# A change to a kernel

A Trainium2 kernel in Tile for eight cores. Each change is traced through the code before it is run; then its result is given, and at the end why.

## The inputs

From the reference program:

~~~python
kernel_name = 'mk_adj_seq_d1_adj_r2_a7f8b7'
~~~

The reference program's inputs, by name, type and shape, before any split over the cores:

~~~text
x: bfloat16 [8, 1024, 256]
adj: bfloat16 [8, 1024, 1024]
L0_gnn_Wq: bfloat16 [256, 256]
L0_gnn_bq: bfloat16 [256]
L0_gnn_Wk: bfloat16 [256, 256]
L0_gnn_bk: bfloat16 [256]
L0_gnn_Wv: bfloat16 [256, 256]
L0_gnn_bv: bfloat16 [256]
L0_gnn_Wo: bfloat16 [256, 256]
L0_gnn_bo: bfloat16 [256]
L0_gnn_gamma: bfloat16 [256]
L0_gnn_beta: bfloat16 [256]
~~~

## The kernel

This version passes the check below.

~~~python
import math
import concourse.bass as bass
from concourse import mybir
from concourse.libnrt import ArmIdentity, PhysicalAddress, get_dma_mask_from_physical
from concourse.masks import make_identity
BF = mybir.dt.bfloat16
F32 = mybir.dt.float32
AF = mybir.ActivationFunctionType
OP = mybir.AluOpType
N, D, H, DK = 1024, 256, 8, 32
NT = N // 128
CH = [(0, 2), (2, 2), (4, 2), (6, 1), (7, 1)]
SCALE = 1.0 / math.sqrt(DK)
LOGICAL = [ArmIdentity(k, n=128).logical for k in range(128)]
def input_shard_spec():
    b = ("core_a", "core_b", "hbm")
    return {"x": (b, None, None), "adj": (b, None, None)}
def kernel(tc, ins, outs):
    nc = tc.nc
    x, adj, out = ins["x"][:, :, :], ins["adj"][:, :, :], outs[0][:, :, :]
    W = {k: ins["L0_gnn_W" + k][:, :] for k in "qkvo"}
    B = {k: ins["L0_gnn_b" + k][:] for k in "qkvo"}
    with (
        tc.tile_pool(name="const", bufs=1) as cp,
        tc.tile_pool(name="work", bufs=6) as wp,
        tc.tile_pool(name="small", bufs=4) as sp,
        tc.tile_pool(name="ps_s", bufs=3, space=bass.MemoryType.PSUM) as ps_s,
        tc.tile_pool(name="ps_o", bufs=1, space=bass.MemoryType.PSUM) as ps_o,
        tc.tile_pool(name="ps_m", bufs=1, space=bass.MemoryType.PSUM) as ps_m,
    ):
        ident = cp.tile([128, 128], BF, name="ident")
        make_identity(nc, ident[:])
        xr = x[0].rearrange("(p t) d -> p t d", t=NT)
        ar = adj[0].rearrange("(p t) k -> p t k", t=NT)
        xs = [cp.tile([128, 2, D], BF, name=f"xs{i}") for i in range(4)]
        wn = {k: cp.tile([128, 2, D], BF, name=f"wn_{k}") for k in "qkvo"}
        adjn = [cp.tile([128, nt, N], BF, name=f"adjn{c}") for c, (_, nt) in enumerate(CH)]
        bqk = cp.tile([4, 128], BF, name="bqk")
        bv2 = cp.tile([2, 128], BF, name="bv2")
        bo = cp.tile([1, D], BF, name="bo")
        gb = cp.tile([128, 2, D], BF, name="gb")
        def load_x(eng, i):
            eng.dma_start(xs[i][:], xr[:, 2 * i : 2 * i + 2, :])
        def load_w(eng, k):
            eng.dma_start(wn[k][:], W[k].rearrange("(a p) d -> p a d", p=128))
        def load_adj(eng, c):
            t0, nt = CH[c]
            eng.dma_start(adjn[c][:], ar[:, t0 : t0 + nt, :])
        load_x(nc.sync, 0)
        nc.scalar.dma_start(wn["k"][:, 0, :], W["k"][0:128, :])
        nc.sync.dma_start(wn["q"][:, 0, :], W["q"][0:128, :])
        nc.scalar.dma_start(bqk[0:2, :], B["q"].rearrange("(g p) -> g p", p=128))
        nc.scalar.dma_start(bqk[2:4, :], B["k"].rearrange("(g p) -> g p", p=128))
        load_x(nc.sync, 1)
        load_x(nc.sync, 2)
        load_x(nc.sync, 3)
        load_w(nc.sync, "v")
        load_adj(nc.sync, 0)
        nc.sync.dma_start(wn["k"][:, 1, :], W["k"][128:256, :])
        nc.sync.dma_start(wn["q"][:, 1, :], W["q"][128:256, :])
        load_adj(nc.sync, 1)
        load_w(nc.sync, "o")
        nc.sync.dma_start(bv2[:], B["v"].rearrange("(g p) -> g p", p=128))
        nc.sync.dma_start(bo[:], B["o"].unsqueeze(0))
        nc.sync.dma_start(gb[:, 0, :], ins["L0_gnn_gamma"][:].unsqueeze(0).to_broadcast([128, D]))
        nc.sync.dma_start(gb[:, 1, :], ins["L0_gnn_beta"][:].unsqueeze(0).to_broadcast([128, D]))
        for c in range(2, len(CH)):
            load_adj(nc.sync, c)
        one = cp.tile([128, 128], BF, name="one")
        nc.vector.memset(one[:], 1.0)
        mhalf = cp.tile([128, 2], F32, name="mhalf")
        nc.vector.memset(mhalf[:], -0.5)
        warm = sp.tile([128, 1], F32, name="warm")
        nc.scalar.activation(warm[:], mhalf[:, 0:1], AF.Exp)
        wT = {k: cp.tile([128, 2, D], BF, name=f"wT_{k}") for k in "qkvo"}
        xT = cp.tile([128, 2, N], BF, name="xT")
        qT = cp.tile([128, 2, N], BF, name="qT")
        kT = cp.tile([128, 2, N], BF, name="kT")
        v_sb = cp.tile([128, NT, H, DK + 1], BF, name="v_sb")
        nc.vector.memset(v_sb[:, :, :, DK : DK + 1], 1.0)
        adjT = [cp.tile([128, NT, nt, 128], BF, name=f"adjT{c}") for c, (_, nt) in enumerate(CH)]
        bT = cp.tile([128, 4], F32, name="bT")
        bvT = cp.tile([128, 2], BF, name="bvT")
        brow = cp.tile([1, D], BF, name="brow")
        onat = [cp.tile([128, nt, 2, 128], BF, name=f"onat{c}") for c, (_, nt) in enumerate(CH)]
        oT = [cp.tile([128, 2, nt * 128], BF, name=f"oT{c}") for c, (_, nt) in enumerate(CH)]
        ysb = [cp.tile([128, nt, D], BF, name=f"ysb{c}") for c, (_, nt) in enumerate(CH)]
        recv = [cp.tile([128, 8, nt * D], BF, name=f"recv{c}") for c, (_, nt) in enumerate(CH)]
        outv = out.rearrange("r (p t) d -> p r t d", t=NT)
        S_, V_ = nc.scalar, nc.vector
        LAST = len(CH) - 1
        fins = {}
        def ps(pool, shape, dt):
            if pool == "s":
                return ps_s.tile(shape, dt, name="s_ps", tag="s")
            if pool == "o":
                return ps_o.tile(shape, dt, name="o_ps", tag="o")
            return ps_m.tile(shape, dt, name="m_ps", tag="m")
        def evict(eng, dst, src, bias=None):
            if eng is nc.scalar:
                if bias is None:
                    nc.scalar.copy(dst, src)
                else:
                    nc.scalar.activation(dst, src, AF.Identity, bias=bias)
            elif bias is None:
                nc.vector.tensor_copy(dst, src)
            else:
                nc.vector.tensor_scalar(dst, src, bias, None, op0=OP.add)
        def w_mm(pt, k, gs):
            for a in range(2):
                for n, g in enumerate(gs):
                    nc.tensor.transpose(
                        pt[:, a, n * 128 : (n + 1) * 128], wn[k][:, g, a * 128 : (a + 1) * 128], ident[:]
                    )
        def x_mm(pt, i):
            for a in range(2):
                for j in range(2):
                    nc.tensor.transpose(
                        pt[:, a, j * 128 : (j + 1) * 128], xs[i][:, j, a * 128 : (a + 1) * 128], ident[:]
                    )
        def proj_mm(pp, k, g, i):
            for a in range(2):
                nc.tensor.matmul(
                    pp, wT[k][:, a, g * 128 : (g + 1) * 128], xT[:, a, i * 256 : (i + 1) * 256], start=(a == 0), stop=(a == 1)
                )
        def w_step(k, pool="m"):
            pt = ps(pool, [128, 2, 256], BF)
            w_mm(pt, k, [0, 1])
            return lambda: evict(V_, wT[k][:], pt[:])
        def wkq1_step():
            pt = ps("m", [128, 2, 2, 128], BF)
            w_mm(pt[:, 0], "k", [1])
            w_mm(pt[:, 1], "q", [1])
            def ev():
                evict(V_, wT["k"][:, :, 128:256], pt[:, 0])
                evict(V_, wT["q"][:, :, 128:256], pt[:, 1])
            return ev
        def p_step(k, g, pairs, pool="m"):
            pp = ps(pool, [128, len(pairs) * 256], F32)
            for n, i in enumerate(pairs):
                proj_mm(pp[:, n * 256 : (n + 1) * 256], k, g, i)
            dst = (kT if k == "k" else qT)[:, g, pairs[0] * 256 : (pairs[-1] + 1) * 256]
            col = (2 if k == "k" else 0) + g
            return lambda: evict(V_, dst, pp[:], bias=bT[:, col : col + 1])
        def v_step(i, pool="m"):
            pp = ps(pool, [128, 2, D], F32)
            for j in range(2):
                for a in range(2):
                    nc.tensor.matmul(
                        pp[:, j, :], xT[:, a, (2 * i + j) * 128 : (2 * i + j + 1) * 128], wT["v"][:, a, :],
                        start=(a == 0), stop=(a == 1),
                    )
            return lambda: evict(
                V_, v_sb[:, 2 * i : 2 * i + 2, :, 0:DK], pp[:].rearrange("p t (h d) -> p t h d", h=H)
            )
        def brow_step():
            pt = ps("m", [128, 2], BF)
            nc.tensor.transpose(pt[:], bv2[:], ident[0:2, 0:2])
            nc.vector.tensor_copy(bvT[:], pt[:])
            pb = ps("m", [1, D], F32)
            for a in range(2):
                nc.tensor.matmul(pb[:], bvT[:, a : a + 1], wT["o"][:, a, :], start=(a == 0), stop=False)
            nc.tensor.matmul(pb[:], one[0:1, 0:1], bo[:], start=False, stop=True)
            return lambda: evict(V_, brow[:], pb[:])
        def adj_step(c, hf, pool="m"):
            nt = CH[c][1]
            nj = 8 // nt
            pt = ps(pool, [128, nj, nt, 128], BF)
            src = adjn[c][:].rearrange("p t (k j) -> p t j k", j=NT)
            for j in range(nj):
                for t in range(nt):
                    nc.tensor.transpose(pt[:, j, t, :], src[:, t, hf * nj + j, :], ident[:])
            return lambda: nc.vector.tensor_scalar(
                adjT[c][:, hf * nj : hf * nj + nj, :, :], pt[:], 1e-8, None, op0=OP.max
            )
        def o_step(c, gs, pool="m"):
            nt = CH[c][1]
            pt = ps(pool, [128, len(gs), nt, 128], BF)
            for n, g in enumerate(gs):
                for t in range(nt):
                    nc.tensor.transpose(pt[:, n, t, :], onat[c][:, t, g, :], ident[:])
            return lambda: evict(
                V_, oT[c][:, gs[0] : gs[-1] + 1, :], pt[:].rearrange("p g t q -> p g (t q)")
            )
        pys = {}
        def y_res(c, pool="m"):
            t0, nt = CH[c]
            py = pys[c] = ps(pool, [128, nt, D], F32)
            for t in range(nt):
                tt = t0 + t
                nc.tensor.matmul(py[:, t, :], ident[:], xs[tt // 2][:, tt % 2, :], start=(t == 0), stop=False,
                                 skip_group_check=True)
                nc.tensor.matmul(py[:, t, :], one[0:1, 0:128], brow[:], start=False, stop=False, skip_group_check=True)
        def y_proj(c, gs):
            nt = CH[c][1]
            for t in range(nt):
                for g in gs:
                    nc.tensor.matmul(
                        pys[c][:, t, :], oT[c][:, g, t * 128 : (t + 1) * 128], wT["o"][:, g, :],
                        start=False, stop=(g == 1), skip_group_check=True,
                    )
        def y_ln(c):
            nt = CH[c][1]
            py = pys[c]
            st = sp.tile([128, nt, 6], F32, name="st")
            mv = sp.tile([128, nt, 2], F32, name="mv")
            rs = sp.tile([128, nt], F32, name="rs")
            z = sp.tile([128, nt, D], F32, name="z")
            for t in range(nt):
                nc.vector.bn_stats(st[:, t, :], py[:, t, :])
            for t in range(nt):
                nc.vector.bn_aggr(mv[:, t, :], st[:, t, :])
            nc.vector.tensor_scalar(rs[:], mv[:, :, 1], 1e-5, None, op0=OP.add)
            nc.gpsimd.tensor_tensor(rs[:], rs[:], mhalf[:, 0:nt], op=OP.pow)
            for t in range(nt):
                nc.vector.scalar_tensor_tensor(
                    z[:, t, :], py[:, t, :], mv[:, t, 0:1], gb[:, 0, :], op0=OP.subtract, op1=OP.mult
                )
            def fin():
                for t in range(nt):
                    nc.vector.scalar_tensor_tensor(
                        ysb[c][:, t, :], z[:, t, :], rs[:, t : t + 1], gb[:, 1, :], op0=OP.mult, op1=OP.add
                    )
            fins[c] = fin
        with tc.collective(
            replica_groups=[list(range(8))], shared_outs=[r[:] for r in recv], sems=len(CH)
        ) as cc:
            def exchange(c):
                t0, nt = CH[c]
                for arm in tc.SwitchCoreId([mybir.EngineType.Pool, mybir.EngineType.SP], n=128):
                    me = arm.logical % 8
                    base = int(arm) // 8 * 8
                    zero = next(PhysicalAddress.from_phys(k) for k in range(base, base + 8) if LOGICAL[k] % 8 == 0)
                    if me:
                        cc.remote_dma(
                            recv[c][:, me, :],
                            ysb[c][:].rearrange("p t d -> p (t d)"),
                            remote_sem=cc.sems[c],
                            pid=zero.pnc,
                            routing_id=zero.rid,
                            dma_engine_mask=get_dma_mask_from_physical(arm.pa.phys, zero.phys),
                        )
                    else:
                        total = sum(
                            bin(get_dma_mask_from_physical(k, zero.phys)).count("1")
                            for k in range(base, base + 8)
                            if k != zero.phys
                        )
                        if c == 0:
                            cc.wait_entry_barrier(synchronizes=[recv[0][:]])
                        cc.wait_inc(cc.sems[c], total, acquire=[recv[c][:]])
                        nc.sync.dma_start(outv[:, 0, t0 : t0 + nt, :], ysb[c][:])
                        nc.sync.dma_start(
                            outv[:, 1:8, t0 : t0 + nt, :],
                            recv[c][:, 1:8, :].rearrange("p r (t d) -> p r t d", t=nt),
                        )
            bats = []
            for c, (t0, nt) in enumerate(CH):
                for g in range(2):
                    nb = 2 * nt
                    bats += [(c, g, i, nb) for i in range(nb)]
            n = len(bats)
            sps, pes, pms, ops = {}, {}, {}, {}
            fill = [None]
            def score(b):
                c, g, i, nb = bats[b]
                t0, nt = CH[c]
                nk = NT // nb
                s = [ps("s", [128, 2, nk, nt * 128], F32) for _ in range(2)]
                for k2 in range(nk):
                    kt = i * nk + k2
                    for h in range(4):
                        r = h * DK
                        nc.tensor.matmul(
                            s[h // 2][:, h % 2, k2, :],
                            kT[r : r + DK, g, kt * 128 : (kt + 1) * 128],
                            qT[r : r + DK, g, t0 * 128 : (t0 + nt) * 128],
                            start=True,
                            stop=True,
                        )
                sps[b] = s
            def soft(b):
                pes[b] = wp.tile([128, 4, 512], BF, name="pe")
                s = sps.pop(b)
                for pr in range(2):
                    nc.scalar.activation(
                        pes[b][:, 2 * pr : 2 * pr + 2, :],
                        s[pr][:].rearrange("p h k q -> p h (k q)"),
                        AF.Exp,
                        scale=SCALE,
                    )
            def mask(b, eng, lo, hi):
                c, g, i, nb = bats[b]
                nt = CH[c][1]
                nk = NT // nb
                if b not in pms:
                    pms[b] = wp.tile([128, 4, nk, nt * 128], BF, name="pm")
                eng.tensor_tensor(
                    pms[b][:, lo:hi].rearrange("p h k q -> p h (k q)"),
                    pes[b][:, lo:hi, :],
                    adjT[c][:, i * nk : (i + 1) * nk, :, :]
                    .rearrange("p k t q -> p (k t q)")
                    .unsqueeze(1)
                    .to_broadcast([128, hi - lo, 512]),
                    op=OP.mult,
                )
            def pv(b):
                c, g, i, nb = bats[b]
                nt = CH[c][1]
                nk = NT // nb
                if i == 0:
                    full = ps("o", [128, 512], F32)
                    ops[c, g] = full[:, 0 : nt * 4 * (DK + 1)].rearrange("p (t h d) -> p t h d", t=nt, h=4)
                    fill[0] = full
                o, pm = ops[c, g], pms[b]
                for h in range(4):
                    for k2 in range(nk):
                        kt = i * nk + k2
                        for t in range(nt):
                            nc.tensor.matmul(
                                o[:, t, h, :],
                                pm[:, h, k2, t * 128 : (t + 1) * 128],
                                v_sb[:, kt, g * 4 + h, :],
                                start=(i == 0 and k2 == 0 and h == 0 and t == 0),
                                stop=(i == nb - 1 and k2 == nk - 1 and h == 3 and t == nt - 1),
                                skip_group_check=True,
                            )
                if b > 3:
                    for _ in range(5):
                        nc.tensor.matmul(
                            fill[0][:, 384:512], ident[:], ident[:], start=False, stop=False, skip_group_check=True
                        )
            def norm(b):
                c, g, i, nb = bats[b]
                nt = CH[c][1]
                if i == nb - 1:
                    o = ops[c, g]
                    rc = sp.tile([128, nt, 4, 1], F32, name="rc")
                    nc.vector.reciprocal(rc[:], o[:, :, :, DK : DK + 1])
                    nc.vector.tensor_tensor(
                        onat[c][:, :, g, :].rearrange("p t (h d) -> p t h d", h=4),
                        o[:, :, :, 0:DK],
                        rc[:].to_broadcast([128, nt, 4, DK]),
                        op=OP.mult,
                    )
            ET = mybir.EngineType
            with tc.manual_schedule(engines={ET.PE, ET.DVE, ET.Activation, ET.Pool}):
                wu = ps("m", [128, 512], F32)
                for _ in range(16):
                    nc.tensor.matmul(wu[:, 0:128], one[:], one[:], start=True, stop=True)
                wk0 = ps("s", [128, 2, 128], BF)
                w_mm(wk0, "k", [0])
                evict(V_, wT["k"][:, :, 0:128], wk0[:])
                x0 = ps("s", [128, 2, 256], BF)
                x_mm(x0, 0)
                evict(S_, xT[:, :, 0:256], x0[:])
                wq0 = ps("s", [128, 2, 128], BF)
                w_mm(wq0, "q", [0])
                evict(V_, wT["q"][:, :, 0:128], wq0[:])
                x1 = ps("o", [128, 2, 256], BF)
                x_mm(x1, 1)
                bp = ps("m", [128, 4], BF)
                nc.tensor.transpose(bp[:], bqk[:], ident[0:4, 0:4])
                nc.vector.tensor_copy(bT[:], bp[:])
                kp = ps("s", [128, 256], F32)
                proj_mm(kp[:], "k", 0, 0)
                qp = ps("s", [128, 256], F32)
                proj_mm(qp[:], "q", 0, 0)
                evict(V_, kT[:, 0, 0:256], kp[:], bias=bT[:, 2:3])
                evict(S_, qT[:, 0, 0:256], qp[:], bias=bT[:, 0:1])
                evict(V_, xT[:, :, 256:512], x1[:])
                x2 = ps("s", [128, 2, 2, 512], BF)
                x_mm(x2[:, 0, :, 0:256], 2)
                x_mm(x2[:, 0, :, 256:512], 3)
                evict(V_, xT[:, :, 512:1024], x2[:, 0, :, 0:512])
                score(0)
                p_step("k", 0, [1])()
                w_mm(x2[:, 1, :, 0:256], "v", [0, 1])
                evict(V_, wT["v"][:], x2[:, 1, :, 0:256])
                A, C = {}, {}
                A[0] = [lambda: p_step("k", 0, [2, 3], "o")]
                C[0] = [lambda: adj_step(0, 0)]
                A[1] = [lambda: v_step(0, "o"), wkq1_step]
                C[1] = [lambda: adj_step(0, 1, "o")]
                A[2] = [lambda: p_step("k", 1, [0, 1]), lambda: p_step("q", 1, [0, 1], "o")]
                C[2] = [lambda: v_step(1)]
                A[3] = [lambda: v_step(2, "o"), lambda: p_step("k", 1, [2, 3])]
                C[3] = [lambda: v_step(3, "o")]
                A[4] = [lambda: p_step("q", 0, [1])]
                A[5] = [lambda: adj_step(1, 0)]
                A[6] = [lambda: adj_step(1, 1)]
                A[7] = [lambda: w_step("o")]
                C[7] = [brow_step]
                A[8] = [lambda: p_step("q", 0, [2, 3])]
                C[8] = [lambda: p_step("q", 1, [2, 3])]
                PV = {4: [0, 1], 5: [2, 3], 6: [4]}
                nxt = 5
                for w in range(7, n + 2):
                    PV[w] = []
                    while nxt <= w - 2 and nxt < n and len(PV[w]) < 2:
                        PV[w].append(nxt)
                        nxt += 1
                def put(d, w, f):
                    d.setdefault(w, []).append(f)
                D1, D2 = {}, {}
                f = 0
                for c, (t0, nt) in enumerate(CH):
                    nb = 2 * nt
                    if c > 1:
                        put(A, f - (3 if c == LAST else 2), lambda c=c: adj_step(c, 0))
                        if nt == 2:
                            put(A, f - 1, lambda c=c: adj_step(c, 1))
                    e = f + 2 * nb + 1
                    if c < LAST - 1:
                        put(C, e + 1, lambda c=c: put(D1, e_of[c] + 2, o_step(c, [0, 1])))
                        put(C, e + 2, lambda c=c: y_res(c))
                        put(C, e + 3, lambda c=c: y_proj(c, [0, 1]))
                        put(D2, e + 4, lambda c=c: y_ln(c))
                        put(D2, e + 5, lambda c=c: (fins[c](), exchange(c)))
                    f += 2 * nb
                e_of = {}
                f = 0
                for c, (t0, nt) in enumerate(CH):
                    e_of[c] = f + 4 * nt + 1
                    f += 4 * nt
                def dmask(b):
                    if b < n - 1:
                        mask(b, nc.vector, 2 if pool2(b) else 1, 4)
                    else:
                        mask(b, nc.vector, 2, 4)
                def pool2(b):
                    return b % 2 == 1 and 4 < b < n - 3
                for w in range(n):
                    soft(w)
                    evs = [fn() for fn in A.get(w, [])]
                    for fn in D1.get(w, []):
                        fn()
                    if evs:
                        evs.pop(0)()
                    if w:
                        dmask(w - 1)
                    for e in evs:
                        e()
                    for fn in D2.get(w, []):
                        fn()
                    pvs = PV.get(w, [])
                    for b in pvs[:1]:
                        pv(b)
                        norm(b)
                    if w + 1 < n:
                        score(w + 1)
                    for fn in C.get(w, []):
                        e = fn()
                        if e:
                            e()
                    for b in pvs[1:]:
                        pv(b)
                        norm(b)
                    if w < n - 1:
                        mask(w, nc.gpsimd, 0, 2 if pool2(w) else 1)
                p, l = LAST - 1, LAST
                o_step(p, [0, 1], "s")()
                y_res(p, "s")
                y_res(l)
                y_proj(p, [0, 1])
                mask(n - 1, nc.vector, 0, 2)
                dmask(n - 2)
                pv(n - 2)
                mask(n - 1, nc.vector, 2, 4)
                o_step(l, [0], "s")()
                pv(n - 1)
                y_proj(l, [0])
                norm(n - 1)
                y_ln(p)
                o_step(l, [1], "s")()
                y_proj(l, [1])
                fins[p]()
                exchange(p)
                y_ln(l)
                fins[l]()
                exchange(l)
~~~

## The check

Each version is built for the chip and then run in the instruction-level simulator with its race detector on. The run must end, and the outputs must be finite and agree with the reference within bounds. A version can fail by a data race, a semaphore race, a deadlock, NaN or inf, wrong values, a read of memory that it has not written, or a refusal by the build. The simulator fills memory that was never written with NaN and refuses most reads of bytes that still belong to an earlier tile. Tile gives a tile its slot at its first write; tiles of one tag take their slots in the order in which the code first writes them, while other ready work may be reordered; a deadlock over slots is found when the kernel is built.

## Change 1, to the kernel above

~~~diff
--- before.py
+++ after.py
@@ -199,29 +199,20 @@
                         pys[c][:, t, :], oT[c][:, g, t * 128 : (t + 1) * 128], wT["o"][:, g, :],
                         start=False, stop=(g == 1), skip_group_check=True,
                     )
-        def y_ln(c):
-            nt = CH[c][1]
+        def y_ln(c, t):
             py = pys[c]
-            st = sp.tile([128, nt, 6], F32, name="st")
-            mv = sp.tile([128, nt, 2], F32, name="mv")
-            rs = sp.tile([128, nt], F32, name="rs")
-            z = sp.tile([128, nt, D], F32, name="z")
-            for t in range(nt):
-                nc.vector.bn_stats(st[:, t, :], py[:, t, :])
-            for t in range(nt):
-                nc.vector.bn_aggr(mv[:, t, :], st[:, t, :])
-            nc.vector.tensor_scalar(rs[:], mv[:, :, 1], 1e-5, None, op0=OP.add)
-            nc.gpsimd.tensor_tensor(rs[:], rs[:], mhalf[:, 0:nt], op=OP.pow)
-            for t in range(nt):
-                nc.vector.scalar_tensor_tensor(
-                    z[:, t, :], py[:, t, :], mv[:, t, 0:1], gb[:, 0, :], op0=OP.subtract, op1=OP.mult
-                )
-            def fin():
-                for t in range(nt):
-                    nc.vector.scalar_tensor_tensor(
-                        ysb[c][:, t, :], z[:, t, :], rs[:, t : t + 1], gb[:, 1, :], op0=OP.mult, op1=OP.add
-                    )
-            fins[c] = fin
+            st = sp.tile([128, 6], F32, name="st")
+            mv = sp.tile([128, 2], F32, name="mv")
+            rs = sp.tile([128, 1], F32, name="rs")
+            z = sp.tile([128, D], F32, name="z")
+            nc.vector.bn_stats(st[:], py[:, t, :])
+            nc.vector.bn_aggr(mv[:], st[:])
+            nc.vector.tensor_scalar(rs[:], mv[:, 1:2], 1e-5, None, op0=OP.add)
+            nc.gpsimd.tensor_tensor(rs[:], rs[:], mhalf[:, 0:1], op=OP.pow)
+            nc.vector.scalar_tensor_tensor(z[:], py[:, t, :], mv[:, 0:1], gb[:, 0, :], op0=OP.subtract, op1=OP.mult)
+            fins[c, t] = lambda: nc.vector.scalar_tensor_tensor(
+                ysb[c][:, t, :], z[:], rs[:], gb[:, 1, :], op0=OP.mult, op1=OP.add
+            )
         with tc.collective(
             replica_groups=[list(range(8))], shared_outs=[r[:] for r in recv], sems=len(CH)
         ) as cc:
@@ -325,8 +316,8 @@
                                 stop=(i == nb - 1 and k2 == nk - 1 and h == 3 and t == nt - 1),
                                 skip_group_check=True,
                             )
-                if b > 3:
-                    for _ in range(5):
+                if 3 < b < n - 2:
+                    for _ in range(4):
                         nc.tensor.matmul(
                             fill[0][:, 384:512], ident[:], ident[:], start=False, stop=False, skip_group_check=True
                         )
@@ -402,31 +393,31 @@
                         nxt += 1
                 def put(d, w, f):
                     d.setdefault(w, []).append(f)
-                D1, D2 = {}, {}
+                D1, D2, X = {}, {}, {}
                 f = 0
                 for c, (t0, nt) in enumerate(CH):
                     nb = 2 * nt
                     if c > 1:
-                        put(A, f - (3 if c == LAST else 2), lambda c=c: adj_step(c, 0))
+                        put(A, f - (3 if c == LAST else 1), lambda c=c: adj_step(c, 0))
                         if nt == 2:
-                            put(A, f - 1, lambda c=c: adj_step(c, 1))
+                            put(A, f + 1, lambda c=c: adj_step(c, 1))
                     e = f + 2 * nb + 1
                     if c < LAST - 1:
-                        put(C, e + 1, lambda c=c: put(D1, e_of[c] + 2, o_step(c, [0, 1])))
+                        put(C, e + 1, lambda c=c, e=e: put(D1, e + 2, o_step(c, [0, 1])))
                         put(C, e + 2, lambda c=c: y_res(c))
                         put(C, e + 3, lambda c=c: y_proj(c, [0, 1]))
-                        put(D2, e + 4, lambda c=c: y_ln(c))
-                        put(D2, e + 5, lambda c=c: (fins[c](), exchange(c)))
+                        put(D2, e + 4, lambda c=c: y_ln(c, 0))
+                        put(D2, e + 5, lambda c=c: fins[c, 0]())
+                        put(D2, e + 5, lambda c=c: y_ln(c, 1))
+                        put(D2, e + 6, lambda c=c: fins[c, 1]())
+                        put(X, e + 6, lambda c=c: exchange(c))
                     f += 2 * nb
-                e_of = {}
-                f = 0
-                for c, (t0, nt) in enumerate(CH):
-                    e_of[c] = f + 4 * nt + 1
-                    f += 4 * nt
+                p, l = LAST - 1, LAST
                 def dmask(b):
                     if b < n - 1:
                         mask(b, nc.vector, 2 if pool2(b) else 1, 4)
                     else:
+                        mask(b, nc.vector, 1, 2)
                         mask(b, nc.vector, 2, 4)
                 def pool2(b):
                     return b % 2 == 1 and 4 < b < n - 3
@@ -456,26 +447,28 @@
                     for b in pvs[1:]:
                         pv(b)
                         norm(b)
-                    if w < n - 1:
-                        mask(w, nc.gpsimd, 0, 2 if pool2(w) else 1)
-                p, l = LAST - 1, LAST
-                o_step(p, [0, 1], "s")()
+                    mask(w, nc.gpsimd, 0, 2 if pool2(w) else 1)
+                    for fn in X.get(w, []):
+                        fn()
+                    if w == n - 2:
+                        ev_o = o_step(p, [0, 1], "s")
+                ev_o()
                 y_res(p, "s")
                 y_res(l)
                 y_proj(p, [0, 1])
-                mask(n - 1, nc.vector, 0, 2)
-                dmask(n - 2)
+                fins[p - 1, 1]()
+                exchange(p - 1)
                 pv(n - 2)
-                mask(n - 1, nc.vector, 2, 4)
+                dmask(n - 1)
                 o_step(l, [0], "s")()
                 pv(n - 1)
                 y_proj(l, [0])
+                y_ln(p, 0)
                 norm(n - 1)
-                y_ln(p)
                 o_step(l, [1], "s")()
                 y_proj(l, [1])
-                fins[p]()
+                y_ln(l, 0)
+                fins[p, 0]()
                 exchange(p)
-                y_ln(l)
-                fins[l]()
+                fins[l, 0]()
                 exchange(l)
~~~

### Trace

1. Hunks in order.
 - `y_ln(c)` becomes `y_ln(c, t)`. Tags st, mv, rs, z of `small` (bufs 4) now hold one token tile each; `fins` is keyed `(c, t)`.
 - `pv`: filler matmuls run for `3 < b < n - 2`, four rather than five, into `fill[0][:, 384:512]` (tag o).
 - Schedule: `adj_step` for c > 1 moves from f-2 and f-1 to f-1 and f+1; LAST stays at f-3. The `D2` entries become four, and a new `X` holds `exchange(c)` at e+6.
 - `dmask(n-1)` gains `mask(b, nc.vector, 1, 2)`. The Pool mask now runs for every w.
 - Loop end: `X` is drained, and `ev_o = o_step(p, [0, 1], "s")` is created at w = n-2.
 - Tail: reordered, with `fins[p - 1, 1]()` and `exchange(p - 1)` added. `e_of` is removed.

2. The counts. nt is 2,2,2,1,1, so nb is 4,4,4,2,2 and each c contributes 2·nb batches: 8,8,8,4,4, so n = 32. f is 0,8,16,24,28. For c = 0,1,2, e = f + 2·nb + 1 = 9, 17, 25. PV from w = 7 is [w-2], ending with pv(29) at w = 31. p = 3, l = 4.

3. `y_ln` operands. `bn_stats(st[:], py[:, t, :])` reads one PSUM slice of 256 fp32 and writes SBUF. `mv[:, 1:2]` and `rs[:]` are [128,1]. The Pool pow reads rs and mhalf, both SBUF, so GPSIMD touches no PSUM. The lambda closes over function arguments c, t and local z, rs, so there is no late binding. z has 4 slots; between y_ln(2,1) at w = 30 and its last use in the tail no other z tile is written. This closes.

4. Does the longer life of `py` in tag m (one slot) cause a cycle? For c = 0: o_step at C[10], evicted at D1[11], y_res at C[11], y_proj at C[12], y_ln(0,0) at D2[13], y_ln(0,1) at D2[14]. The old `adj_step(2,0)` at A[14] would want slot m before D2[14]; it is now at A[15]. For c = 1: py lives from C[19] to D2[22]; A[17] precedes C[18] and A[23] follows. For c = 2: py lives from C[27] to D2[30]; A[25] precedes C[26]. No m tile is requested inside these spans.

5. Is adjT still written before it is read? c = 2: hf 0 covers key tiles 0..3, evicted at w = 15; batch 16 is first masked by Pool at the end of w = 16. hf 1 covers tiles 4..7, evicted at w = 17; batch 18 (i = 2, nk = 2) needs tile 4 at w = 18. c = 3: nj = 8, w = 23, before batch 24. c = 4: w = 25, before batch 28. All hold.

6. Masks of the last batch. At w = 31 Pool masks head 0 (pool2(31) is false because 31 is not below 29). `dmask(31)` in the tail masks heads 1 and 2..3, so pm[31] is full before pv(31). `dmask(30)` runs at w = 31 by `if w: dmask(w - 1)`, and the Pool share of batch 30 runs at w = 30, so removing the tail's `dmask(n - 2)` loses nothing.

7. `ev_o`: at the end of w = 30, norm(27) has run (pv(27) at w = 29), so onat[3] is complete. Tag s has 3 slots; score(31) was issued in w = 30 and takes two after soft(30) frees batch 30's tiles, leaving one for o_step. `ev_o()` runs after soft(31), and y_res(p,"s") then finds freed slots. No cycle appears.

8. Filler columns 384:512 lie beyond 264 (nt = 2) or 132 (nt = 1) columns, so they miss the accumulators; skipping them for b ≥ 30 changes no value.

9. Does each exchange run exactly once? `put(X, e + 6, lambda c=c: exchange(c))` gives X[15], X[23], X[31]. The loop is `for w in range(n)`, which includes w = 31, so `for fn in X.get(w, [])` calls exchange(2) at w = 31. `put(D2, e + 6, lambda c=c: fins[c, 1]())` likewise runs fins[2,1] at D2[31]. Then the tail prints `fins[p - 1, 1]()` and `exchange(p - 1)` with p - 1 = 2. Nothing guards either one. Thus ysb[2][:, 1, :] is written twice and exchange(2) is issued twice; exchanges 0, 1, 3, 4 occur once.

10. What the second exchange(2) does on cores 1..7: a second `cc.remote_dma(recv[2][:, me, :], ..., remote_sem=cc.sems[2])`, adding the same increments again to core 0's semaphore. Core 0 does `cc.wait_inc(cc.sems[2], total, acquire=[recv[2][:]])` twice, with `total` counting one DMA from each of the seven peers. No line lets a sender wait for core 0's first wait before its second send; `wait_entry_barrier` is only for c == 0.

11. Can the first wait be met by the wrong increments? A fast peer may finish both sends before a slow peer finishes its first. Its second set then fills up the count, and the first wait passes without the slow peer's data. The Trainium skill's DMA page describes this hazard: two DMAs in flight on one semaphore let the later one's early engine completions fill the earlier one's count. The same holds across different peers here. The second wait does not repair the first.

12. The data side: after the first wait core 0's sync DMA reads `recv[2][:, 1:8, :]` into `outv`, while a peer's second write to the same bytes may land, also unordered. The bytes have equal values, because fins[2,1] recomputes `ysb[2][:, 1, :]` from the same z and rs, so wrong values are not the natural symptom. All 2·total increments do arrive, so a hang is not expected either.

13. Weighing. The local rescheduling in steps 3 to 8 holds. The certain fault is the doubled exchange(2): the same increments go twice to sems[2] while two waits of `total` stand on it, with no cross-core order between the second sends and the first wait. The companion is a data race on recv[2], which a detector could name instead. How the builder treats a second remote_dma on one collective semaphore is not in the printed lines. The forecast is a failure, first as a semaphore race on sems[2], with the data race on recv[2] second.

Verdict before the run: it fails with a semaphore race (chance of passing: 6 in 100).

### Result

The version failed with a data race.

~~~text
concourse.bass_interp.WorkerRaceCondition: Worker process crashed during simulation: 1 (exit code 1)
Worker 1 raised bass_rust.RaceCondition: Multi-core race on recv2_195: prior op issued by core 3, current op issued by core 3 (detected on core 0)
WRITE(recv2_195) without proper synchronization with prior op WRITE(recv2_195) that updates collective_2_88 to 16, but this WRITE only waited on collective_2_88 >= 0.
Prior Instruction I-2086 :  PL RemoteDMAHostgenTriggerAnt wait:S[monotonic_255]>=R[Pool_monotonic_255_cnt] out=[dt.bfloat16@recv2_195_set+1536:[[4096, 128], [1, 512]]] in=[dt.bfloat16@ysb2_190_set:[[512, 128], [1, 512]]] local_sem_update=SyncUpdate(sync_type='semaphore', id=122, ant_name='DMAHOSTGEN3_88', update_mode='sem-add-imm', update_value=16, update_reg=None) dma_engine_masks=[65535] alu_ops=[0] n_srcs=[1] n_dsts=[1] dst_core_ids=[4] dst_routing_ids=[0] dst_write_sems=[103] dst_write_sem_names=['collective_2_88'] src_core_ids=[256] src_read_sems=[256] src_read_sem_names=['']  layer=timed [cut]
Current Instruction I-2257 :  PL RemoteDMAHostgenTriggerAnt wait:S[monotonic_255]>=R[Pool_monotonic_255_cnt] out=[dt.bfloat16@recv2_195_set+1536:[[4096, 128], [1, 512]]] in=[dt.bfloat16@ysb2_190_set:[[512, 128], [1, 512]]] local_sem_update=SyncUpdate(sync_type='semaphore', id=106, ant_name='DMAHOSTGEN0_88', update_mode='sem-add-imm', update_value=16, update_reg=None) dma_engine_masks=[65535] alu_ops=[0] n_srcs=[1] n_dsts=[1] dst_core_ids=[4] dst_routing_ids=[0] dst_write_sems=[103] dst_write_sem_names=['collective_2_88'] src_core_ids=[256] src_read_sems=[256] src_read_sem_names=['']  layer=tim [cut]
Prior Instruction Traceback:
File "kernel.py", line 452, in kernel
fn()
File "kernel.py", line 413, in <lambda>
put(X, e + 6, lambda c=c: exchange(c))
File "kernel.py", line 226, in exchange
cc.remote_dma(
~~~

## Trying a fix

Step 9 found it; step 12 named the race. Prior I-2086 is the `X[31]` send (line 452) and I-2257 likely the tail's, its traceback being absent: core 3 writes `recv2_195` at +1536 twice. The unguarded tail pair is surplus, so it goes; the scheduled pair stays.

~~~diff
--- before.py
+++ after.py
@@ -457,6 +457,4 @@
                 y_res(l)
                 y_proj(p, [0, 1])
-                fins[p - 1, 1]()
-                exchange(p - 1)
                 pv(n - 2)
                 dmask(n - 1)
~~~

With the tail pair gone, `fins[2, 1]` runs once at `D2[31]` and `exchange(2)` once at `X[31]`, so each peer writes its part of `recv[2]` once and core 0 announces `total` once. No tile or wait is added. What remains is a fault hidden behind the race, in the moved slots of tags m and s or the last masks; a recount of their order finds none. Chance of passing: 93 in 100.

The patched version passed the check.

The pass confirms that the doubled pair was the fault and that no second one lay behind it in this check; the patched version was not run on a chip. It cures the fault and adds no order. It gives up only the tail copy of the pair. Leaving `fins[2, 1]` and `exchange(2)` out of `D2[31]` and `X[31]` instead would also leave one send. The try's "step 12 named the race" is inexact: step 12 paired core 0's read with a peer's second write, while the message pairs one sender's two writes.

## Why change 1 failed

The rule that decides the case is the detector's: two remote writes of the same bytes by two different instructions, here I-2086 and I-2257, must be ordered through the semaphore that the first one raises. The DMA page of the Trainium skill agrees that one queue does not order the writes of two DMAs.

Before the change each chunk had one send: the loop called `exchange(c)` for `c < LAST - 1`, and the tail called it only for `p` and `l`.

On a chip nothing printed shows harm from this; only the checker objects.

The trace in hindsight. Step 9 found the doubled exchange. Step 13 ranked it wrongly: "first as a semaphore race on sems[2], with the data race on recv[2] second". Step 12 paired the peer's second write only with core 0's read; it never paired the sender's first write with its second. Step 10 had already noted that no line makes a sender wait for core 0's first wait before its second send, and that pair needs no other core to be slow or fast. The tail's `fins[2, 1]` rewrites `ysb[2]`, so it waits for the first send's read of that source, but this does not order the first send's write at core 0.

Step 11 also treated `cc.wait_inc` as an executed wait that could pass early. By default it only declares a count, and the dependants of `acquire=[recv[c][:]]` wait for it. "The second wait does not repair the first" is likely false for the result: the second pair of stores, after the larger count, would rewrite the same rows of `outv` with complete data (not run). Steps 2 to 8 hold on recount, and the pass of the patched version agrees.

To carry over. When a drain moves into a scheduled slot, evaluate the slot's index against the loop's last trip and look for a leftover tail call. If a remote send runs twice into one slice, pair the sender's own two writes before weighing its semaphore's waits.
